# A change to a kernel

A Trainium2 kernel in raw Bass. Each change is traced through the code before it is run; then its result is given, and at the end why.

## The inputs

From the reference program:

~~~python
kernel_name = 'mk_gnn_ffn_d4_gnn_r16_d9afd5'
~~~

The reference program's inputs, by name, type and shape:

~~~text
x: float32 [625, 512]
src: int32 [20000]
dst: int32 [20000]
edge_type_32: int32 [20000]
edge_weight: float32 [20000]
edge_weight1: float32 [20000, 1]
L0_gnn_weight: float32 [8, 512, 512]
L0_gnn_bias: float32 [512]
L0_ffn_Wg: float32 [512, 16]
L0_ffn_bg: float32 [16]
L0_ffn_We: float32 [16, 512, 512]
L0_ffn_be: float32 [16, 512]
L1_gnn_W_conv: float32 [512, 128]
L1_gnn_b_conv: float32 [128]
L1_gnn_W_lin: float32 [128, 512]
L1_gnn_b_lin: float32 [512]
L1_ffn_gate_weight: float32 [1, 512, 8]
L1_ffn_experts: float32 [8, 512, 512]
L2_gnn_bases: float32 [8, 512, 512]
L2_gnn_w_comp: float32 [32, 8]
L2_gnn_h_bias: float32 [512]
L2_ffn_W_ih: float32 [4, 2048, 512]
L2_ffn_W_hh: float32 [4, 2048, 512]
L2_ffn_b_ih: float32 [4, 2048]
L2_ffn_b_hh: float32 [4, 2048]
L2_ffn_W_sel: float32 [4, 1536]
L2_ffn_b_sel: float32 [4]
L3_gnn_W1: float32 [512, 1024]
L3_gnn_att_src1: float32 [4, 256]
L3_gnn_att_dst1: float32 [4, 256]
L3_gnn_b1: float32 [1024]
L3_gnn_W2: float32 [1024, 1024]
L3_gnn_att_src2: float32 [4, 256]
L3_gnn_att_dst2: float32 [4, 256]
L3_gnn_b2: float32 [1024]
L3_gnn_fcW: float32 [1024, 512]
L3_gnn_fcb: float32 [512]
L3_ffn_r_w1: float32 [512, 128]
L3_ffn_r_b1: float32 [128]
L3_ffn_r_w2: float32 [128, 3]
L3_ffn_r_b2: float32 [3]
L3_ffn_wq0: float32 [512, 512]
L3_ffn_wk0: float32 [512, 512]
L3_ffn_wv0: float32 [512, 512]
L3_ffn_wo0: float32 [512, 512]
L3_ffn_wq1: float32 [512, 512]
L3_ffn_wk1: float32 [512, 256]
L3_ffn_wv1: float32 [512, 256]
L3_ffn_wo1: float32 [512, 512]
L3_ffn_wq2: float32 [512, 512]
L3_ffn_wk2: float32 [512, 64]
L3_ffn_wv2: float32 [512, 64]
L3_ffn_wo2: float32 [512, 512]
~~~

## The kernel

This version passes the check below. Parts that the changes do not touch are left out, as marked.

~~~python
from contextlib import ExitStack
import concourse.bass as bass
from concourse import mybir
from concourse.alu_op_type import AluOpType as ALU
F32 = mybir.dt.float32
F16 = mybir.dt.float16
BF16 = mybir.dt.bfloat16
U32 = mybir.dt.uint32
I32 = mybir.dt.int32
ACT = mybir.ActivationFunctionType
X_AXIS = mybir.AxisListType.X
RMAX = bass.bass_isa.ReduceOp.absmax
N = 625
D = 512
R = 125
NT = N // R
KC = D // 128
# ... lines 18 to 25 left out
    B = Buffers()
    B.I = I
    def sb(name, shape, dt):
        return ctx.enter_context(nc.sbuf_tensor(name, shape, dt))
    def sem(name):
        return ctx.enter_context(nc.semaphore(name))
    B.x = sb("x", [R, NT, D], F32)
    B.xn_full = sb("xn", [128, NT * D], F32)
    B.xn = B.xn_full[0:R, :].rearrange("p (j d) -> p j d", j=NT)
    B.xnT = sb("xnT", [128, KC * N], F32)
    B.ident = sb("ident", [128, 128], F32)
    B.iota_h = sb("iota_h", [R, N], F16)
    B.iota_f = sb("iota_f", [R, N], F32)
    B.ones = sb("ones", [128, 128], F32)
    B.zero = sb("zero", [128, 512], BF16)
    B.srci = sb("srci", [R, ET], I32)
    B.w = sb("w", [R, ET], F32)
    B.srcf = sb("srcf", [R, ET], F32)
    B.dstf = sb("dstf", [R, ET], F32)
    B.cnt = sb("cnt", [R, NT, N], F32)
    B.wdeg = sb("wdeg", [R, NT], F32)
    B.stats = sb("ln_stats_sb", [R, NT, 6], F32)
    B.mv = sb("ln_mv", [R, NT, 2], F32)
    B.var = sb("ln_var_sb", [R, NT], F32)
    B.root = sb("ln_root", [R, NT], F32)
    B.rstd = sb("ln_rstd_sb", [R, NT], F32)
    B.bank = [ctx.enter_context(nc.psum_tensor(f"bank{i}", [128, 512], F32)) for i in range(8)]
    B.ln_stats, B.ln_aggr, B.ln_rstd, B.ln_norm, B.ln_turn, B.ln_xnT, B.ln_var, B.ln_sqrt = [
        sem(n) for n in ("ln_stats", "ln_aggr", "ln_rstd", "ln_norm", "ln_turn", "ln_xnT", "ln_var", "ln_sqrt")]
    B.ln_calls = 0
    return B
def load_constants(nc, B):
    I = B.I
    with ExitStack() as ctx:
        loaded = ctx.enter_context(nc.semaphore("const_loaded"))
        block = ctx.enter_context(nc.Block())
        @block.sync
        def _(sp):
            sp.dma_start(B.x[:], I["x"].rearrange("(j p) d -> p j d", p=R)).then_inc(loaded, 16)
            sp.dma_start(B.ident[:], I["c_ident"]).then_inc(loaded, 16)
            sp.wait_ge(loaded, 32)
        @block.vector
        def _(dve):
            nc.vector.memset(B.ones[:], 1.0)
            nc.vector.memset(B.zero[:], 0.0)
        @block.gpsimd
        def _(pool):
            nc.gpsimd.iota(B.iota_f[:], [[1, N]], base=0, channel_multiplier=0,
                           allow_small_or_imprecise_dtypes=True)
            nc.gpsimd.iota(B.iota_h[:], [[1, N]], base=0, channel_multiplier=0,
                           allow_small_or_imprecise_dtypes=True)
# ... lines 77 to 107 left out
        def _(pe):
            for j in range(NT):
                pe.wait_ge(B.ln_norm, base + j + 1)
                for c in range(KC):
                    t = nc.tensor.transpose(B.bank[j][:, c * R:(c + 1) * R],
                                            B.xn[:, j, c * 128:(c + 1) * 128], B.ident[0:R, 0:R])
                t.then_inc(B.ln_turn, 1)
        @block.scalar
        def _(act):
            act.wait_ge(B.ln_var, call + 1)
            nc.scalar.activation(B.root[:], B.var[:], ACT.Sqrt).then_inc(B.ln_sqrt, 1)
            for j in range(NT):
                act.wait_ge(B.ln_turn, base + j + 1)
                nc.scalar.copy(B.xnT[:].rearrange("p (c n) -> p c n", c=KC)[:, :, j * R:(j + 1) * R],
                               B.bank[j][:, 0:KC * R].rearrange("p (c n) -> p c n", c=KC)).then_inc(B.ln_xnT, 1)
def count_edges(nc, ctx, B):
    I = B.I
    def sb(name, shape, dt):
        return here.enter_context(nc.sbuf_tensor(name, shape, dt))
    def sem(name):
        return nc.alloc_semaphore(name)
    (loaded, cast, wsplit, hot_ready, hot_used, wcols, done) = [
        sem("cnt_" + n) for n in "loaded cast wsplit hot_ready hot_used wcols done".split()]
    evac = sem("cnt_evac")
    S = N + 3
# ... lines 133 to 139 left out
        block = here.enter_context(nc.Block())
# ... lines 141 to 143 left out
        def _(sp):
            for dst, name in ((B.srci, "src"), (dsti, "dst"), (B.w, "edge_weight")):
                sp.dma_start(dst[:], I[name].rearrange("(p k) -> p k", p=R)).then_inc(loaded, 16)
# ... lines 147 to 195 left out
def chebyshev(nc, ctx, B):
    I = B.I
    K = I["L0_gnn_weight"].shape[0]
    def sb(name, shape, dt):
        return here.enter_context(nc.sbuf_tensor(name, shape, dt))
    def sem(name):
        return nc.alloc_semaphore(name)
# ... lines 203 to 206 left out
    w_loaded = (w_loaded0, w_loaded1)
    xnT = B.xnT[:].rearrange("p (c n) -> p c n", c=KC)
    with ExitStack() as here:
        wk = sb("cheb_w", [128, 2, KC, D], F32)
        bias = sb("cheb_bias", [1, D], F32)
# ... lines 212 to 219 left out
        block = here.enter_context(nc.Block())
        @block.sync
        def _(sp):
            sp.dma_start(bias[:], I["L0_gnn_bias"].rearrange("(a d) -> a d", a=1)).then_inc(bias_loaded, 16)
            for i, k in enumerate(reversed(range(K))):
                if i >= 2:
                    sp.wait_ge(w_used, i - 1)
                sp.dma_start(wk[:, i % 2], I["L0_gnn_weight"][k].rearrange("(c p) n -> p c n", p=128)
                             ).then_inc(w_loaded[i % 2], 16)
# ... lines 229 to 276 left out
        def _(act):
            act.wait_ge(dinv_step, 3)
            nc.scalar.activation(root[:], deg[:], ACT.Sqrt).then_inc(root_done, 1)
# ... lines 280 to 322 left out
def route_expert(nc, ctx, B):
    I = B.I
    EX = I["L0_ffn_Wg"].shape[1]
    def sb(name, shape, dt):
        return here.enter_context(nc.sbuf_tensor(name, shape, dt))
    def sem(name):
        return nc.alloc_semaphore(name)
# ... lines 330 to 333 left out
    xnT = B.xnT[:].rearrange("p (c n) -> p c n", c=KC)
    with ExitStack() as here:
# ... lines 336 to 344 left out
        score = sb("route_score", [1, EX], F32)
        total_e = sb("route_total_e", [1, 1], F32)
        inv = sb("route_inv", [1, 1], F32)
        best = sb("route_best", [1, 8], F32)
        pick = sb("route_pick", [1, 8], U32)
        gate = sb("route_gate", [1, 1], F32)
        gates = sb("route_gates", [R, 1], F32)
        block = here.enter_context(nc.Block())
# ... lines 353 to 386 left out
        def _(act):
            act.wait_ge(top_step, 4)
            nc.scalar.activation(score[:], logit[:], ACT.Exp, bias=neg_top[:], accum_out=total_e[:]
                                 ).then_inc(exp_done, 1)
# ... lines 391 to 413 left out
def gcn(nc, ctx, B):
    I = B.I
    H = I["L1_gnn_W_conv"].shape[1]
    def sb(name, shape, dt):
        return here.enter_context(nc.sbuf_tensor(name, shape, dt))
    def sem(name):
        return nc.alloc_semaphore(name)
    (loaded, deg_step, root_done, rsqrt_step, h_done, h_scaled, h_stored, idx_kept, hot_ready,
     hot_used, agg_done, agg_kept, bias_ready, bias_done, out_done) = [sem("gcn_" + n) for n in (
         "loaded deg_step root_done rsqrt_step h_done h_scaled h_stored idx_kept hot_ready "
         "hot_used agg_done agg_kept bias_ready bias_done out_done").split()]
# ... lines 425 to 427 left out
    xnT = B.xnT[:].rearrange("p (c n) -> p c n", c=KC)
    with ExitStack() as here:
# ... lines 430 to 442 left out
        hot = sb("gcn_hot", [R, 2, N], F32)
        aggT = sb("gcn_aggT", [H, N], F32)
        block = here.enter_context(nc.Block())
        @block.sync
        def _(sp):
            sp.dma_start(wc[:], I["L1_gnn_W_conv"].rearrange("(c p) h -> p c h", p=128)).then_inc(loaded, 16)
            sp.dma_start(wl[:], I["L1_gnn_W_lin"]).then_inc(loaded, 16)
            sp.dma_start(bc[:], I["L1_gnn_b_conv"].rearrange("(h a) -> h a", a=1)).then_inc(loaded, 16)
            sp.dma_start(bl[:], I["L1_gnn_b_lin"].rearrange("(a d) -> a d", a=1)).then_inc(loaded, 16)
            sp.wait_ge(h_scaled, NT)
            sp.dma_start(h_dram.rearrange("(j p) h -> p j h", p=R), h[:]).then_inc(h_stored, 16)
# ... lines 454 to 466 left out
        def _(dve):
# ... lines 468 to 481 left out
            def hots(k, b):
# ... lines 483 to 511 left out
        def _(act):
            act.wait_ge(deg_step, 3)
            nc.scalar.activation(root[:], deg[:], ACT.Sqrt).then_inc(root_done, 1)
# ... lines 515 to 549 left out
def choose_experts(nc, ctx, B):
    I = B.I
# ... lines 552 to 554 left out
    def sb(name, shape, dt):
        return here.enter_context(nc.sbuf_tensor(name, shape, dt))
    def sem(name):
        return nc.alloc_semaphore(name)
    (g_loaded, w_loaded0, w_loaded1, logit_done, step, sum_done, gates_ready, gatesT_done, pick_step, taken_ready,
     taken_done, prod_done, added) = [sem("choose_" + n) for n in (
         "g_loaded w_loaded0 w_loaded1 logit_done step sum_done gates_ready gatesT_done pick_step taken_ready "
         "taken_done prod_done added").split()]
    w_loaded = (w_loaded0, w_loaded1)
    xnT = B.xnT[:].rearrange("p (c n) -> p c n", c=KC)
# ... lines 565 to 579 left out
        block = here.enter_context(nc.Block())
# ... lines 581 to 686 left out
def relational(nc, ctx, B):
    with nc.sbuf_tensor("rel_largest", [128, L2_BASES + 2], F32) as largest:
        B.largest = largest
# ... lines 690 to 695 left out
def relational_rows(nc, ctx, B):
    I = B.I
    NB = I["L2_gnn_bases"].shape[0]
# ... lines 699 to 704 left out
    def sb(name, shape, dt):
        return here.enter_context(nc.sbuf_tensor(name, shape, dt))
    def sem(name):
        return nc.alloc_semaphore(name)
    (comp_loaded, mix_ready, filled, kept_v, kept_a, last_stored, base_looked) = [sem("rel_" + n) for n in (
        "comp_loaded mix_ready filled kept_v kept_a last_stored base_looked").split()]
    w_loaded = [sem(f"rel_w_loaded{b}") for b in range(NB)]
# ... lines 712 to 715 left out
    B.rel_h = nc.dram_tensor("rel_h", (N * NR, D), F32, kind="Internal").ap()
    xnT = B.xnT[:].rearrange("p (c n) -> p c n", c=KC)
# ... lines 718 to 731 left out
        same = sb("rel_same", [128, GROUP], F32)
        mix = sb("rel_mix", [128, GROUP, NR], F32)
        ho = sb("rel_h_sb", [128, 3, Q, D], F32)
        block = here.enter_context(nc.Block())
# ... lines 736 to 887 left out
BUFS = 4
def relational_sum(nc, ctx, B):
    I = B.I
    NR = I["c_w_compT"].shape[1]
    NB = L2_BASES
    def sb(name, shape, dt):
        return here.enter_context(nc.sbuf_tensor(name, shape, dt))
    def sem(name):
        return nc.alloc_semaphore(name)
# ... lines 897 to 902 left out
    with ExitStack() as here:
        et = sb("sum_et", [R, ET], I32)
        norm = sb("sum_norm", [R, ET], F32)
        bias = sb("sum_bias", [1, D], F32)
# ... lines 907 to 911 left out
        hot = sb("sum_hot", [R, BUFS, N], F16)
        mx = sb("sum_mx", [128, 3], F32)
        mxa = sb("sum_mxa", [128, 3], F32)
        bound = sb("sum_bound", [128, 1], F32)
        expo = sb("sum_expo", [128, 1], I32)
        code = sb("sum_code", [128, 2], I32)
        bits = sb("sum_bits", [128, 2], I32)
        scale, inv = bits[0:R, 0:1].bitcast(F32), bits[0:R, 1:2].bitcast(F32)
        block = here.enter_context(nc.Block())
        @block.sync
        def _(sp):
            sp.dma_start(et[:], I["edge_type_32"].rearrange("(p k) -> p k", p=R)).then_inc(loaded, 16)
            sp.dma_start(norm[:], I["edge_weight1"].rearrange("(p k) a -> p (k a)", p=R)).then_inc(loaded, 16)
            sp.dma_start(bias[:], I["L2_gnn_h_bias"].rearrange("(a d) -> a d", a=1)).then_inc(loaded, 16)
# ... lines 926 to 1000 left out
        def _(act):
            act.wait_ge(norm_ready, 1)
            with act.Fori(0, ET // SLOTS) as g:
                for i in range(SLOTS):
# ... lines 1005 to 1010 left out
                    nc.scalar.activation(parts[:, i % BUFS, 0, :], rows[:, i, :], ACT.Copy,
                                         scale=norm[:, bass.ds(k, 1)]).then_inc(hi_ready, 1)
# ... lines 1013 to 1033 left out
CELLS = 4
# ... lines 1035 to 1042 left out
PIECES = 16
# ... lines 1044 to 1049 left out
def lstm(nc, ctx, B):
    with ExitStack() as here:
        def sb(name, shape, dt):
            return here.enter_context(nc.sbuf_tensor("lstm_" + name, shape, dt))
        L = Buffers()
        L.raw = sb("w", [128, BLOCKS + SHIFT, 512], F32)
        L.inv = sb("inv_scale", [128, 1], F32)
# ... lines 1057 to 1063 left out
def lstm_inputs(nc, ctx, B, L):
    I = B.I
    def sb(name, shape, dt):
        return here.enter_context(nc.sbuf_tensor("xg_" + name, shape, dt))
    def sem(name):
        return nc.alloc_semaphore("xg_" + name)
    (b_loaded, w_bias, bias_step, bias_stored, counts_kept, done, hi_ready, rest_ready, mid_ready, lo_ready, lx_done,
     lx_kept, lx_stored, max_step, max_all, scale_step, scale_ready, high_ready, low_ready) = [sem(n) for n in (
         "b_loaded w_bias bias_step bias_stored counts_kept done hi_ready rest_ready mid_ready lo_ready lx_done "
         "lx_kept lx_stored max_step max_all scale_step scale_ready high_ready low_ready").split()]
    w_loaded = [sem(f"w_loaded{i}") for i in range(2)]
    piece_loaded = [sem(f"piece_loaded{i}") for i in range(PIECES)]
    stored = [sem(f"stored{i}") for i in range(4)]
    GROUPS = GATES * 4
    TILES = GROUPS * NT
    PER = BLOCKS // PIECES
    B.xg = nc.dram_tensor("lstm_xg", (GROUPS, STEPS, 3, 512), BF16, kind="Internal").ap()
    B.bias = nc.dram_tensor("lstm_bias", (GROUPS, 3, 512), BF16, kind="Internal").ap()
    B.lx = nc.dram_tensor("lstm_lx", (STEPS, CELLS), F32, kind="Internal").ap()
    B.cnt_kept = nc.dram_tensor("lstm_cnt", (R, NT, N), F32, kind="Internal").ap()
    xnT = B.xnT[:].rearrange("p (c n) -> p c n", c=KC)
# ... lines 1085 to 1090 left out
    split = L.raw[:].bitcast(F16).rearrange("p n (a k) -> p n a k", a=2)
    with ExitStack() as here:
        w = sb("w", [128, 2, KC, 512], F32)
        ws = sb("ws", [128, KC, CELLS], F32)
        bs = sb("bs", [1, CELLS], F32)
        lx = sb("lx_sb", [R, NT, CELLS], F32)
        mx = sb("mx", [128, PIECES], F32)
        mx1 = sb("mx1", [128, 1], F32)
        mxa = sb("mxa", [128, 1], F32)
        expo = sb("expo", [128, 1], I32)
        code = sb("code", [128, 2], I32)
        bits = sb("bits", [128, 2], I32)
        scale = bits[:, 0:1].bitcast(F32)
        block = here.enter_context(nc.Block())
# ... lines 1105 to 1252 left out
def lstm_steps(nc, ctx, B, L):
    I = B.I
    def sb(name, shape, dt):
        return here.enter_context(nc.sbuf_tensor("step_" + name, shape, dt))
    def sem(name):
        return nc.alloc_semaphore("step_" + name)
# ... lines 1259 to 1270 left out
    score = B.bank[4][0:1, 0:8]
    halves = [(c, a) for c in range(KC) for a in range(2)]
    with ExitStack() as here:
# ... lines 1274 to 1280 left out
        pick = sb("pick", [1, 8], U32)
# ... lines 1282 to 1287 left out
        block = here.enter_context(nc.Block())
# ... lines 1289 to 1291 left out
        def _(sp):
            def load(k, slot):
                for a in range(3):
                    sp.dma_start(xg[16 * a:16 * a + 16, bass.ds(slot * XG_CHUNK, XG_CHUNK), :],
                                 B.xg[:, bass.ds(k * XG_CHUNK, XG_CHUNK), a, :]).then_inc(xg_loaded, 16)
# ... lines 1297 to 1312 left out
        def _(pool):
            def keep(t, n):
                pool.wait_ge(h_ready, n)
                nc.gpsimd.tensor_copy(L.h[:, bass.ds(t * 4, 4)], state[:, 4:8]).then_inc(h_kept, 1)
            keep(0, 1)
            with pool.Fori(1, STEPS) as t:
                keep(t, t + 1)
# ... lines 1320 to 1495 left out
        def _(pe):
            for m in range(NT):
                for c in range(KC):
                    last = nc.tensor.transpose(B.bank[m][0:R, c * 128:(c + 1) * 128], h[:, m * R:(m + 1) * R, c],
                                               B.ident[:])
                last.then_inc(turned, 1)
# ... lines 1502 to 1510 left out
HEADS = 4
HID = 256
HH = HEADS * HID
def graph_attention(nc, ctx, B):
    I = B.I
    with ExitStack() as here:
        def sb(name, shape, dt):
            return here.enter_context(nc.sbuf_tensor(name, shape, dt))
# ... lines 1519 to 1525 left out
        xnT = B.xnT[:].rearrange("p (c n) -> p c n", c=KC)
# ... lines 1527 to 1531 left out
def add_self_loops(nc, ctx, B, G):
    loaded, looped = [nc.alloc_semaphore("loops_" + n) for n in ("loaded", "looped")]
    with nc.Block() as block:
        @block.sync
        def _(sp):
            sp.dma_start(G.sel[:], B.I["c_sel4"].rearrange("h (a r) -> h a r", a=HEADS)).then_inc(loaded, 16)
            sp.wait_ge(loaded, 16)
# ... lines 1539 to 1546 left out
def gat_layer(nc, ctx, B, G, layer, inT, kc):
    I = B.I
    def sb(name, shape, dt):
        return here.enter_context(nc.sbuf_tensor(f"gat{layer}_" + name, shape, dt))
    def sem(name):
        return nc.alloc_semaphore(f"gat{layer}_" + name)
    (w_loaded, v_loaded, h_done, h_kept, step, a_ready, aT_done, aT_ready, row_done, e_ready, leaked, masked, top_ready,
     exp_ready, p_ready, p_turned, pT_kept_a, pT_kept_v, out_done, scaled, kept) = [sem(n) for n in (
         "w_loaded v_loaded h_done h_kept step a_ready aT_done aT_ready row_done e_ready leaked masked top_ready "
         "exp_ready p_ready p_turned pT_kept_a pT_kept_v out_done scaled kept").split()]
    with ExitStack() as here:
        w = sb("w", [128, kc, HH], F32)
        att = sb("att", [R, 2, HH], F32)
        bias = sb("bias", [R, HH], F32)
# ... lines 1561 to 1569 left out
        pT = sb("pT", [R, 2, NT, R], F32)
        total = sb("total", [R, 4], F32)
        inv = sb("inv", [R, 4], F32)
        res = sb("res", [R, 2, HID], F32)
        block = here.enter_context(nc.Block())
        TILES = [(hd, m) for hd in range(HEADS) for m in range(NT)]
        M = len(TILES)
# ... lines 1577 to 1587 left out
        def _(pe):
# ... lines 1589 to 1610 left out
            def turn(i):
# ... lines 1612 to 1641 left out
        def _(act):
# ... lines 1643 to 1657 left out
            def expo(i):
                act.wait_ge(top_ready, 2 * i + 2)
                if i >= 2:
                    act.wait_ge(p_turned, i - 1)
                nc.scalar.activation(p[:, i % 2, :], em[:, i % 2, :], ACT.Exp, bias=neg_top[:, i % 2:i % 2 + 1]
                                     ).then_inc(exp_ready, 1)
            def keep_turned(i):
                act.wait_ge(p_turned, i + 1)
                if i >= 2:
                    act.wait_ge(out_done, i - 1)
                nc.scalar.copy(pT[:, i % 2, 0:4, :].rearrange("p t r -> p (t r)"), B.bank[4][0:R, 0:500]
                               ).then_inc(pT_kept_a, 1)
# ... lines 1670 to 1685 left out
        def _(dve):
# ... lines 1687 to 1705 left out
            def row_max(i):
                dve.wait_ge(masked, i + 1)
                if i >= 2:
                    dve.wait_ge(exp_ready, i - 1)
                nc.vector.tensor_reduce(top[:, i % 2:i % 2 + 1], em[:, i % 2, :], X_AXIS, ALU.max).then_inc(top_ready, 1)
# ... lines 1711 to 1713 left out
            def weigh(i):
                hd, m = TILES[i]
                dve.wait_ge(exp_ready, i + 1)
                nc.vector.tensor_tensor_reduce(p[:, i % 2, :], p[:, i % 2, :], B.cnt[:, m, :], 1.0, 0.0, ALU.mult,
                                               ALU.add, total[:, i % 4:i % 4 + 1]).then_inc(p_ready, 1)
            def keep_turned(i):
                dve.wait_ge(p_turned, i + 1)
                if i >= 2:
                    dve.wait_ge(out_done, i - 1)
                nc.vector.tensor_copy(pT[:, i % 2, 4, :], B.bank[5][0:R, 0:R]).then_inc(pT_kept_v, 1)
            def finish(i):
                hd, m = TILES[i]
                s = slice(i % 4, i % 4 + 1)
                dve.wait_ge(p_ready, i + 1)
                nc.vector.tensor_scalar(total[:, s], total[:, s], 1e-16, None, ALU.add).then_inc(step, 1)
                dve.wait_ge(step, 2 * NT + 2 * i + 1)
                nc.vector.reciprocal(inv[:, s], total[:, s]).then_inc(step, 1)
                dve.wait_ge(step, 2 * NT + 2 * i + 2)
                dve.wait_ge(out_done, i + 1)
                if i >= 2:
                    dve.wait_ge(kept, i - 1)
                nc.vector.scalar_tensor_tensor(out=res[:, i % 2, :], in0=B.bank[6 + i % 2][0:R, 0:HID],
                                               scalar=inv[:, s], in1=bias[:, hd * HID:(hd + 1) * HID],
                                               op0=ALU.mult, op1=ALU.add).then_inc(scaled, 1)
            leak(0)
            for i in range(M + 3):
# ... lines 1740 to 1745 left out
                if 2 <= i <= M + 1:
                    keep_turned(i - 2)
# ... lines 1748 to 1750 left out
        def _(pool):
            for i, (hd, m) in enumerate(TILES):
                pool.wait_ge(leaked, i + 1)
                if i >= 2:
                    pool.wait_ge(exp_ready, i - 1)
                nc.gpsimd.tensor_tensor(em[:, i % 2, :], leaky[:, i % 2, :], G.absent[:, m, :], ALU.add
                                        ).then_inc(masked, 1)
def gat_turn(nc, ctx, B, G, layer):
    turned, kept_a, kept_v = [nc.alloc_semaphore(f"gat_turn{layer}_{n}")
                              for n in ("turned", "kept_a", "kept_v")]
    C = HH // 128
    with nc.Block() as block:
        @block.tensor
        def _(pe):
            for c in range(C):
# ... lines 1766 to 1768 left out
                for m in range(NT):
                    b = 2 * (c % 4)
                    o = B.bank[b][:, m * R:(m + 1) * R] if m < 4 else B.bank[b + 1][:, 0:R]
                    last = nc.tensor.transpose(o, G.out[:, m, c * 128:(c + 1) * 128], B.ident[0:R, 0:R])
                last.then_inc(turned, 1)
        @block.scalar
        def _(act):
            for c in range(C):
                act.wait_ge(turned, c + 1)
                nc.scalar.copy(G.outT[:, c, 0:500], B.bank[2 * (c % 4)][:, 0:500]).then_inc(kept_a, 1)
        @block.vector
        def _(dve):
            for c in range(C):
                dve.wait_ge(turned, c + 1)
                nc.vector.tensor_copy(G.outT[:, c, 500:N], B.bank[2 * (c % 4) + 1][:, 0:R]).then_inc(kept_v, 1)
def gat_head(nc, ctx, B, G):
    I = B.I
    loaded, done = [nc.alloc_semaphore("fc_" + n) for n in ("loaded", "done")]
    C = HH // 128
    with ExitStack() as here:
        w = here.enter_context(nc.sbuf_tensor("fc_w", [128, C, D], F32))
        bias = here.enter_context(nc.sbuf_tensor("fc_bias", [1, D], F32))
        block = here.enter_context(nc.Block())
        @block.sync
        def _(sp):
            sp.dma_start(w[:], I["L3_gnn_fcW"].rearrange("(c p) n -> p c n", p=128)).then_inc(loaded, 16)
            sp.dma_start(bias[:], I["L3_gnn_fcb"].rearrange("(a d) -> a d", a=1)).then_inc(loaded, 16)
        @block.tensor
        def _(pe):
            pe.wait_ge(loaded, 32)
            for m in range(NT):
                nc.tensor.matmul(B.bank[m][0:R, :], B.ones[0:1, 0:R], bias[:], start=True, stop=False)
                for c in range(C):
                    last = nc.tensor.matmul(B.bank[m][0:R, :], G.outT[:, c, m * R:(m + 1) * R], w[:, c, :],
                                            start=False, stop=(c == C - 1))
                last.then_inc(done, 1)
        @block.vector
        def _(dve):
            for m in range(NT):
                dve.wait_ge(done, m + 1)
                nc.vector.tensor_tensor(B.x[:, m, :], B.x[:, m, :], B.bank[m][0:R, :], ALU.add)
AH = 8
DK = D // AH
KV = (8, 4, 1)
def routed_attention(nc, ctx, B):
    I = B.I
    NK = len(KV)
    def sb(name, shape, dt):
# ... lines 1817 to 1834 stand in the diff
        r2 = sb("r2", [128, NK], F32)
        rb2 = sb("rb2", [1, NK], F32)
        total = sb("total", [128, KC], F32)
        mean = sb("mean", [128, KC], F32)
        hidden = sb("hidden", [128, 1], F32)
        logit = sb("logit", [1, 8], F32)
        top = sb("top", [1, 8], F32)
        neg_top = sb("neg_top", [1, 1], F32)
# ... lines 1843 to 1864 stand in the diff
            sp.dma_start(r1[:], I["L3_ffn_r_w1"].rearrange("(c p) n -> p c n", p=128)).then_inc(r_loaded, 16)
# ... lines 1866 to 1878 stand in the diff
            nc.vector.tensor_reduce(total[:], xnT, X_AXIS, ALU.add).then_inc(mean_step, 1)
            dve.wait_ge(mean_step, 2)
            nc.vector.tensor_scalar(mean[:], total[:], 1.0 / N, None, ALU.mult).then_inc(mean_step, 1)
            dve.wait_ge(logit_done, 1)
            nc.vector.tensor_copy(logit[:, 0:NK], B.bank[1][0:1, 0:NK]).then_inc(pick_step, 1)
            dve.wait_ge(pick_step, 1)
            nc.vector.max(top[:], logit[:]).then_inc(pick_step, 1)
            dve.wait_ge(pick_step, 2)
            nc.vector.tensor_scalar(neg_top[:], top[:, 0:1], -1.0, None, ALU.mult).then_inc(pick_step, 1)
# ... lines 1888 to 1967 stand in the diff
            nc.scalar.activation(hidden[:], B.bank[0][:, 0:1], ACT.Relu, bias=rb1[:]).then_inc(hidden_ready, 1)
            act.wait_ge(pick_step, 3)
# ... lines 1970 to 2007 stand in the diff
            pe.wait_ge(mean_step, 3)
            for c in range(KC):
                last = nc.tensor.matmul(B.bank[0][:, 0:1], r1[:, c, :], mean[:, c:c + 1], start=(c == 0),
                                        stop=(c == KC - 1))
            last.then_inc(hidden_done, 1)
# ... lines 2013 to 2103 stand in the diff
            if stage is not count_edges:
# ... lines 2105 to 2111 stand in the diff
    out["c_ident"] = np.eye(128, dtype=np.float32)
    out["c_w_compT"] = np.ascontiguousarray(out.pop("L2_gnn_w_comp").T)
    out["c_same16"] = np.tile(np.eye(16, dtype=np.float32), (8, 1))
    out["c_sel4"] = np.kron(np.eye(4, dtype=np.float32), np.ones((1, 125), np.float32))
    order = [1, 2, 0, 3]
    w = out.pop("L2_ffn_W_ih").reshape(4, 4, 4, 4, 32, 4, 128)[:, order]
    out["c_w_ih"] = np.ascontiguousarray(w.transpose(1, 2, 6, 5, 0, 3, 4).reshape(16, 128, 4, 512))
    w = out.pop("L2_ffn_W_hh").reshape(4, 4, 4, 4, 32, 4, 4, 32)[:, order]
    out["c_w_hh"] = np.ascontiguousarray(w.transpose(0, 5, 7, 6, 2, 1, 3, 4).reshape(4, 128, 16, 512))
    for name in ("b_ih", "b_hh"):
        b = out.pop("L2_ffn_" + name).reshape(4, 4, 4, 4, 32)[:, order]
        out["c_" + name] = np.ascontiguousarray(b.transpose(1, 2, 0, 3, 4).reshape(16, 512))
    rows = np.zeros((128, 4, 128), np.float32)
    for n in range(16):
# ... lines 2126 to 2131 stand in the diff
    out["c_w_sel_state"] = np.ascontiguousarray(np.concatenate([c, h], 2))
    out["c_w_sel_x"] = np.ascontiguousarray(w[:, 1024:].reshape(4, 4, 128).transpose(2, 1, 0))
    return out
def kernel(**inputs):
    import numpy as _np
    import concourse.bacc as _bacc
    from concourse import mybir as _mybir
    from concourse.bass_utils import run_bass_kernel_spmd as _run
    nc = _bacc.Bacc("TRN2", target_bir_lowering=False, num_devices=1)
    arrays, aps = {}, {}
    for name, a in lay_out(inputs).items():
        arrays[f"in_{name}"] = a
        aps[name] = nc.dram_tensor(f"in_{name}", a.shape, _mybir.dt.from_np(a.dtype), kind="ExternalInput").ap()
    out = nc.dram_tensor("out_0", (625, 512), _mybir.dt.from_np(_np.dtype("float32")), kind="ExternalOutput").ap()
    program(nc, aps, out)
    r = _run(nc, [arrays], core_ids=[0])
    return r.results[0]["out_0"]
~~~

## The check

Each version is built for the chip and then run in the instruction-level simulator with its race detector on. The run must end, and the outputs must be finite and agree with the reference within bounds. A version can fail by a data race, a semaphore race, a deadlock, NaN or inf, wrong values, a read of memory that it has not written, or a refusal by the build. The simulator fills memory that was never written with NaN and refuses most reads of bytes that still belong to an earlier tile. The race detector takes semaphore waits and drains, with what follows from them, as order. Queue order serves between TensorE's matmuls and transposes, except in the row-tile case below; on another engine it does not order a compute instruction's write after an earlier compute instruction's read, whatever the distance. It also counts as data races, when nothing orders them, two engines on one PSUM bank and 32-partition quadrant, reads included; two matmuls from different row tiles of one tiling mode into one bank and quadrant; and two Pool instructions in which different Q7 cores both read or both write the same 16 partitions, the cores being counted from each operand's start partition. A wait on an engine's compute instruction covers its earlier compute instructions. Most reads of SBUF or PSUM bytes last written under another tensor's name are refused, padding included.

## Change 1, to the kernel above

~~~diff
--- before.py
+++ after.py
@@ -1817,18 +1817,25 @@
         return here.enter_context(nc.sbuf_tensor("att_" + name, shape, dt))
     def sem(name):
         return nc.alloc_semaphore("att_" + name)
-    (r_loaded, mean_step, hidden_done, hidden_ready, logit_done, pick_step, exp_done, hot_ready, hot_wide,
-     hot_kept, w_mixed, added, qk_done, qk_kept, v_done, v_kept, s_done, max_step, max_ready, exp_ready, inv_step,
-     inv_ready, p_ready, p_turned, pT_kept_a, pT_kept_v, o_done, o_kept, out_done) = [sem(n) for n in (
-         "r_loaded mean_step hidden_done hidden_ready logit_done pick_step exp_done hot_ready hot_wide "
-         "hot_kept w_mixed added qk_done qk_kept v_done v_kept s_done max_step max_ready exp_ready inv_step "
-         "inv_ready p_ready p_turned pT_kept_a pT_kept_v o_done o_kept out_done").split()]
-    STAGES = 3
-    w_loaded = [sem(f"w_loaded{i}") for i in range(STAGES)]
+    (r_loaded, mean_step, hidden_done, hidden_ready, logit_done, pick_step, exp_done, picked, wq_loaded, wk_loaded,
+     wv_loaded, wo_loaded, qk_done, qk_kept, qk_tail_kept, v_done, v_kept, s_done, max_step, max_ready, exp_ready,
+     p_turned, pT_kept_a, pT_kept_v, o_done, inv_ready, o_kept, o_turned, oT_kept, out_done, added,
+     out_stored) = [sem(n) for n in (
+         "r_loaded mean_step hidden_done hidden_ready logit_done pick_step exp_done picked wq_loaded wk_loaded "
+         "wv_loaded wo_loaded qk_done qk_kept qk_tail_kept v_done v_kept s_done max_step max_ready exp_ready "
+         "p_turned pT_kept_a pT_kept_v o_done inv_ready o_kept o_turned oT_kept out_done added "
+         "out_stored").split()]
     xnT = B.xnT[:].rearrange("p (c n) -> p c n", c=KC)
-    PAIRS = [(w, i) for w in "qkvo" for i in range(NK)]
-    TILES = [(hd, m) for hd in range(AH) for m in range(NT)]
+    TILES = [(hd, m) for m in range(NT) for hd in range(AH)]
     M = len(TILES)
+    P_SLOTS = 3
+    def score_big(i):
+        return B.bank[2 * (i % 2)][0:R, 0:500]
+    def score_tail(i):
+        return B.bank[2 * (i % 2) + 1][0:R, 0:R]
+    turn_big = B.bank[4][0:R, 0:500]
+    turn_tail = B.bank[5][0:R, 0:R]
+    sums = B.bank[6][0:R, 0:DK + 1]
     with ExitStack() as here:
         r1 = sb("r1", [128, KC, 128], F32)
         rb1 = sb("rb1", [128, 1], F32)
@@ -1843,22 +1850,20 @@
         score = sb("score", [1, 8], F32)
         best = sb("best", [1, 8], F32)
         pick = sb("pick", [1, 8], U32)
-        pickf = sb("pickf", [1, 1], F32)
-        hot = sb("hot", [1, NK], F32)
-        hots = sb("hots", [128, NK], F32)
-        wstage = sb("wstage", [128, STAGES, KC, D], F32)
-        wmix = sb("wmix", [128, 4, KC, D], F32)
+        wk = sb("wk", [128, KC, D], F32)
+        wq = sb("wq", [128, KC, D], F32)
+        wv = sb("wv", [128, KC, D], F32)
+        wo = sb("wo", [128, KC, D], F32)
         qT = sb("qT", [128, KC, N], F32)
         kT = sb("kT", [128, KC, N], F32)
-        v = sb("v", [R, NT, D], F32)
+        v = sb("v", [R, NT, AH, DK + 1], F32)
         mx = sb("mx", [R, 2, 2], F32)
         nmx = sb("nmx", [R, 2], F32)
-        p = sb("p", [R, 2, N], F32)
-        s2 = sb("s2", [R, 2, 2], F32)
-        ssum = sb("ssum", [R, 2], F32)
-        inv = sb("inv", [R, 2], F32)
-        pT = sb("pT", [R, 2, NT, N], F32)
-        oT = sb("oT", [128, KC, N], F32)
+        p = sb("p", [R, P_SLOTS, N], F32)
+        pT = sb("pT", [R, 2, NT, R], F32)
+        inv = sb("inv", [R, 4], F32)
+        o = sb("o", [R, 2, D], F32)
+        oT = sb("oT", [128, 2, KC, R], F32)
         block = here.enter_context(nc.Block())
         @block.sync
         def _(sp):
@@ -1866,13 +1871,19 @@
             sp.dma_start(rb1[:], I["L3_ffn_r_b1"].rearrange("(p a) -> p a", a=1)).then_inc(r_loaded, 16)
             sp.dma_start(r2[:], I["L3_ffn_r_w2"]).then_inc(r_loaded, 16)
             sp.dma_start(rb2[:], I["L3_ffn_r_b2"].rearrange("(a d) -> a d", a=1)).then_inc(r_loaded, 16)
-            for n, (w, i) in enumerate(PAIRS):
-                width = KV[i] * DK if w in "kv" else D
-                if n >= STAGES:
-                    sp.wait_ge(w_mixed, n - STAGES + 1)
-                sp.dma_start(wstage[:, n % STAGES, :, 0:width],
-                             I[f"L3_ffn_w{w}{i}"].rearrange("(c p) n -> p c n", p=128)
-                             ).then_inc(w_loaded[n % STAGES], 16)
+            sp.wait_ge(picked, 1)
+            e = sp.value_load(pick[0:1, 0:1], min_val=0, max_val=NK - 1)
+            def load(name, dst, loaded):
+                sp.dma_start(dst[:], I[name].rearrange("e (c p) n -> p (e c) n", p=128)[:, bass.ds(e * KC, KC), :]
+                             ).then_inc(loaded, 16)
+            load("c_wk", wk, wk_loaded)
+            load("c_wq", wq, wq_loaded)
+            load("c_wv", wv, wv_loaded)
+            load("c_wo", wo, wo_loaded)
+            for m in range(NT):
+                sp.wait_ge(added, m + 1)
+                sp.dma_start(B.out_rows[:, m, :], B.x[:, m, :]).then_inc(out_stored, 16)
+            sp.wait_ge(out_stored, 16 * NT)
         @block.vector
         def _(dve):
             nc.vector.memset(logit[:], -BIG).then_inc(mean_step, 1)
@@ -1888,80 +1899,54 @@
             dve.wait_ge(exp_done, 1)
             nc.vector.max(best[:], score[:]).then_inc(pick_step, 1)
             dve.wait_ge(pick_step, 4)
-            nc.vector.max_index(pick[:], best[:], score[:]).then_inc(pick_step, 1)
-            dve.wait_ge(pick_step, 5)
-            nc.vector.tensor_copy(pickf[:], pick[:, 0:1]).then_inc(pick_step, 1)
-            dve.wait_ge(pick_step, 6)
-            nc.vector.tensor_scalar(hot[:], B.iota_f[0:1, 0:NK], pickf[:], None, ALU.is_equal).then_inc(hot_ready, 1)
-            dve.wait_ge(hot_wide, 1)
-            nc.vector.tensor_copy(hots[:], B.bank[2][:, 0:NK]).then_inc(hot_kept, 1)
-            dve.wait_ge(hot_kept, 1)
-            for n, (w, i) in enumerate(PAIRS):
-                dve.wait_ge(w_loaded[n % STAGES], 16 * (n // STAGES + 1))
-                kv = KV[i] if w in "kv" else AH
-                if i > 0:
-                    dve.wait_ge(w_mixed, n)
-                rep = AH // kv
-                for c in range(KC):
-                    whole = wmix[:, n // NK, c, :].rearrange("p (g r d) -> p g r d", g=kv, r=rep)
-                    heads = wstage[:, n % STAGES, c, 0:kv * DK].rearrange("p (g d) -> p g d", g=kv)
-                    for r in range(rep):
-                        out = whole[:, :, r, :]
-                        if i == 0:
-                            last = nc.vector.tensor_scalar(out, heads, hots[:, 0:1], None, ALU.mult)
-                        else:
-                            last = nc.vector.scalar_tensor_tensor(out=out, in0=heads, scalar=hots[:, i:i + 1],
-                                                                  in1=out, op0=ALU.mult, op1=ALU.add)
-                last.then_inc(w_mixed, 1)
+            nc.vector.max_index(pick[:], best[:], score[:]).then_inc(picked, 1)
+            nc.vector.memset(v[:, :, :, DK:DK + 1], 1.0).then_inc(v_kept, 1)
             for n in range(2 * KC):
                 dve.wait_ge(qk_done, n + 1)
-                dst = (qT, kT)[n // KC]
-                b = 2 * (n % 2)
-                nc.vector.tensor_copy(dst[:, n % KC, 500:N], B.bank[b + 1][:, 0:R]).then_inc(v_kept, 1)
+                dst = (kT, qT)[n // KC]
+                nc.vector.tensor_copy(dst[:, n % KC, 500:N], B.bank[2 * (n % 2) + 1][:, 0:R]).then_inc(qk_tail_kept, 1)
             for m in range(NT):
                 dve.wait_ge(v_done, m + 1)
-                nc.vector.tensor_copy(v[:, m, :], B.bank[4 + m % 4][0:R, :]).then_inc(v_kept, 1)
+                nc.vector.tensor_copy(v[:, m, :, 0:DK], B.bank[4 + m % 4][0:R, :].rearrange("p (h d) -> p h d", h=AH)
+                                      ).then_inc(v_kept, 1)
             def row_max(i):
-                b, s = 2 * (i % 2), slice(i % 2, i % 2 + 1)
+                j = i % 2
                 dve.wait_ge(s_done, i + 1)
-                nc.vector.tensor_reduce(mx[:, i % 2, 0:1], B.bank[b][0:R, 0:500], X_AXIS, ALU.max).then_inc(max_step, 1)
-                nc.vector.tensor_reduce(mx[:, i % 2, 1:2], B.bank[b + 1][0:R, 0:R], X_AXIS, ALU.max
-                                        ).then_inc(max_step, 1)
+                nc.vector.tensor_reduce(mx[:, j, 0:1], score_big(i), X_AXIS, ALU.max).then_inc(max_step, 1)
+                nc.vector.tensor_reduce(mx[:, j, 1:2], score_tail(i), X_AXIS, ALU.max).then_inc(max_step, 1)
                 dve.wait_ge(max_step, 2 * i + 2)
-                nc.vector.tensor_scalar(nmx[:, s], mx[:, i % 2, 0:1], mx[:, i % 2, 1:2], -(DK ** -0.5), ALU.max,
+                nc.vector.tensor_scalar(nmx[:, j:j + 1], mx[:, j, 0:1], mx[:, j, 1:2], -(DK ** -0.5), ALU.max,
                                         ALU.mult).then_inc(max_ready, 1)
-            def normalize(i):
-                s = slice(i % 2, i % 2 + 1)
-                dve.wait_ge(exp_ready, i + 1)
-                nc.vector.tensor_tensor(ssum[:, s], s2[:, i % 2, 0:1], s2[:, i % 2, 1:2], ALU.add).then_inc(inv_step, 1)
-                dve.wait_ge(inv_step, 2 * i + 1)
-                nc.vector.reciprocal(inv[:, s], ssum[:, s]).then_inc(inv_step, 1)
-                dve.wait_ge(inv_step, 2 * i + 2)
-                nc.vector.tensor_scalar(p[:, i % 2, :], p[:, i % 2, :], inv[:, s], None, ALU.mult).then_inc(p_ready, 1)
             def keep_turned(i):
+                dve.wait_ge(p_turned, i + 1)
+                if i >= 2:
+                    dve.wait_ge(o_done, i - 1)
+                nc.vector.tensor_copy(pT[:, i % 2, 4, :], turn_tail).then_inc(pT_kept_v, 1)
+            def keep_sums(i):
                 hd, m = TILES[i]
-                dve.wait_ge(p_turned, i + 1)
-                if hd >= 2:
-                    dve.wait_ge(o_done, hd - 1)
-                nc.vector.tensor_copy(pT[:, hd % 2, 4, m * R:(m + 1) * R], B.bank[5][0:R, 0:R]).then_inc(pT_kept_v, 1)
-            def keep_out(hd):
-                dve.wait_ge(o_done, hd + 1)
-                lo = DK * (hd % 2)
-                nc.vector.tensor_copy(oT[lo:lo + DK, hd // 2, 500:N], B.bank[7][lo:lo + DK, 0:R]).then_inc(o_kept, 1)
-            for i in range(M + 2):
-                if i >= 2:
-                    keep_turned(i - 2)
-                    if (i - 2) % NT == 1 and i - 2 > NT:
-                        keep_out((i - 2) // NT - 1)
-                if 1 <= i <= M:
-                    normalize(i - 1)
+                s = slice(i % 4, i % 4 + 1)
+                dve.wait_ge(o_done, i + 1)
+                nc.vector.reciprocal(inv[:, s], sums[:, DK:DK + 1]).then_inc(inv_ready, 1)
+                if m >= 2 and hd == 0:
+                    dve.wait_ge(o_turned, m - 1)
+                dve.wait_ge(inv_ready, i + 1)
+                nc.vector.tensor_scalar(o[:, m % 2, hd * DK:(hd + 1) * DK], sums[:, 0:DK], inv[:, s], None, ALU.mult
+                                        ).then_inc(o_kept, 1)
+            def add_out(m):
+                dve.wait_ge(out_done, m + 1)
+                nc.vector.tensor_tensor(B.x[:, m, :], B.x[:, m, :], B.bank[7][0:R, :], ALU.add).then_inc(added, 1)
+            row_max(0)
+            row_max(1)
+            for i in range(M + 1):
                 if i < M:
-                    row_max(i)
-            keep_out(AH - 1)
-            for m in range(NT):
-                dve.wait_ge(out_done, m + 1)
-                nc.vector.tensor_tensor(B.x[:, m, :], B.x[:, m, :], B.bank[m % 4][0:R, :], ALU.add
-                                        ).then_inc(added, 1)
+                    keep_turned(i)
+                if i + 2 < M:
+                    row_max(i + 2)
+                if i >= 1:
+                    keep_sums(i - 1)
+                if i >= AH and i % AH == 6:
+                    add_out(i // AH - 1)
+            add_out(NT - 1)
         @block.scalar
         def _(act):
             act.wait_ge(hidden_done, 1)
@@ -1970,38 +1955,35 @@
             nc.scalar.activation(score[:], logit[:], ACT.Exp, bias=neg_top[:]).then_inc(exp_done, 1)
             for n in range(2 * KC):
                 act.wait_ge(qk_done, n + 1)
-                dst = (qT, kT)[n // KC]
+                dst = (kT, qT)[n // KC]
                 nc.scalar.copy(dst[:, n % KC, 0:500], B.bank[2 * (n % 2)][:, 0:500]).then_inc(qk_kept, 1)
             def expo(i):
-                b = 2 * (i % 2)
+                j = i % 2
                 act.wait_ge(max_ready, i + 1)
-                if i >= 2:
-                    act.wait_ge(p_turned, i - 1)
-                    act.wait_ge(inv_step, 2 * (i - 2) + 1)
-                nc.scalar.activation(p[:, i % 2, 0:500], B.bank[b][0:R, 0:500], ACT.Exp, bias=nmx[:, i % 2:i % 2 + 1],
-                                     scale=DK ** -0.5, accum_out=s2[:, i % 2, 0:1])
-                nc.scalar.activation(p[:, i % 2, 500:N], B.bank[b + 1][0:R, 0:R], ACT.Exp,
-                                     bias=nmx[:, i % 2:i % 2 + 1], scale=DK ** -0.5, accum_out=s2[:, i % 2, 1:2]
+                if i >= P_SLOTS:
+                    act.wait_ge(p_turned, i - P_SLOTS + 1)
+                nc.scalar.activation(p[:, i % P_SLOTS, 0:500], score_big(i), ACT.Exp, bias=nmx[:, j:j + 1], scale=DK ** -0.5)
+                nc.scalar.activation(p[:, i % P_SLOTS, 500:N], score_tail(i), ACT.Exp, bias=nmx[:, j:j + 1], scale=DK ** -0.5
                                      ).then_inc(exp_ready, 1)
             def keep_turned(i):
-                hd, m = TILES[i]
                 act.wait_ge(p_turned, i + 1)
-                if hd >= 2:
-                    act.wait_ge(o_done, hd - 1)
-                nc.scalar.copy(pT[:, hd % 2, 0:4, m * R:(m + 1) * R],
-                               B.bank[4][0:R, 0:500].rearrange("p (t r) -> p t r", t=4)).then_inc(pT_kept_a, 1)
-            def keep_out(hd):
-                act.wait_ge(o_done, hd + 1)
-                lo = DK * (hd % 2)
-                nc.scalar.copy(oT[lo:lo + DK, hd // 2, 0:500], B.bank[6][lo:lo + DK, 0:500]).then_inc(o_kept, 1)
-            for i in range(M + 2):
                 if i >= 2:
-                    keep_turned(i - 2)
-                    if (i - 2) % NT == 1 and i - 2 > NT:
-                        keep_out((i - 2) // NT - 1)
-                if i < M:
-                    expo(i)
-            keep_out(AH - 1)
+                    act.wait_ge(o_done, i - 1)
+                nc.scalar.copy(pT[:, i % 2, 0:4, :].rearrange("p t r -> p (t r)"), turn_big).then_inc(pT_kept_a, 1)
+            def keep_oT(m):
+                act.wait_ge(o_turned, m + 1)
+                if m >= 2:
+                    act.wait_ge(out_done, m - 1)
+                nc.scalar.copy(oT[:, m % 2].rearrange("p c r -> p (c r)"), B.bank[7][:, 0:500]).then_inc(oT_kept, 1)
+            expo(0)
+            expo(1)
+            for i in range(M):
+                keep_turned(i)
+                if i + 2 < M:
+                    expo(i + 2)
+                if i >= AH and i % AH == 2:
+                    keep_oT(i // AH - 1)
+            keep_oT(NT - 1)
         @block.tensor
         def _(pe):
             pe.wait_ge(r_loaded, 64)
@@ -2013,91 +1995,94 @@
             pe.wait_ge(hidden_ready, 1)
             nc.tensor.matmul(B.bank[1][0:1, 0:NK], B.ones[0:1, 0:1], rb2[:], start=True, stop=False)
             nc.tensor.matmul(B.bank[1][0:1, 0:NK], hidden[:], r2[:], start=False, stop=True).then_inc(logit_done, 1)
-            pe.wait_ge(hot_ready, 1)
-            nc.tensor.matmul(B.bank[2][:, 0:NK], B.ones[0:1, :], hot[:], start=True, stop=True).then_inc(hot_wide, 1)
-            pe.wait_ge(hot_kept, 1)
+            pe.wait_ge(wk_loaded, 16)
             for n in range(2 * KC):
-                which, c2 = n // KC, n % KC
-                pe.wait_ge(w_mixed, NK * (which + 1))
+                c2 = n % KC
+                if n == KC:
+                    pe.wait_ge(wq_loaded, 16)
                 if n >= 2:
                     pe.wait_ge(qk_kept, n - 1)
-                    pe.wait_ge(v_kept, n - 1)
+                    pe.wait_ge(qk_tail_kept, n - 1)
                 b = 2 * (n % 2)
                 for c in range(KC):
-                    wt = wmix[:, which, c, c2 * 128:(c2 + 1) * 128]
+                    wt = (wk, wq)[n // KC][:, c, c2 * 128:(c2 + 1) * 128]
                     nc.tensor.matmul(B.bank[b][:, 0:500], wt, xnT[:, c, 0:500], start=(c == 0), stop=(c == KC - 1))
                     last = nc.tensor.matmul(B.bank[b + 1][:, 0:R], wt, xnT[:, c, 500:N], start=(c == 0),
                                             stop=(c == KC - 1))
                 last.then_inc(qk_done, 1)
-            pe.wait_ge(w_mixed, 3 * NK)
+            pe.wait_ge(wv_loaded, 16)
             for m in range(NT):
                 if m >= 4:
-                    pe.wait_ge(v_kept, 2 * KC + m - 3)
+                    pe.wait_ge(v_kept, m - 2)
                 for c in range(KC):
-                    last = nc.tensor.matmul(B.bank[4 + m % 4][0:R, :], xnT[:, c, m * R:(m + 1) * R], wmix[:, 2, c, :],
+                    last = nc.tensor.matmul(B.bank[4 + m % 4][0:R, :], xnT[:, c, m * R:(m + 1) * R], wv[:, c, :],
                                             start=(c == 0), stop=(c == KC - 1))
                 last.then_inc(v_done, 1)
             pe.wait_ge(qk_kept, 2 * KC)
-            pe.wait_ge(v_kept, 2 * KC + NT)
+            pe.wait_ge(qk_tail_kept, 2 * KC)
             def scores(i):
                 hd, m = TILES[i]
-                lo, b = DK * (hd % 2), 2 * (i % 2)
+                lo = DK * (hd % 2)
                 if i >= 2:
                     pe.wait_ge(exp_ready, i - 1)
                 q = qT[lo:lo + DK, hd // 2, m * R:(m + 1) * R]
-                nc.tensor.matmul(B.bank[b][0:R, 0:500], q, kT[lo:lo + DK, hd // 2, 0:500], start=True, stop=True)
-                nc.tensor.matmul(B.bank[b + 1][0:R, 0:R], q, kT[lo:lo + DK, hd // 2, 500:N], start=True, stop=True
+                nc.tensor.matmul(score_big(i), q, kT[lo:lo + DK, hd // 2, 0:500], start=True, stop=True)
+                nc.tensor.matmul(score_tail(i), q, kT[lo:lo + DK, hd // 2, 500:N], start=True, stop=True
                                  ).then_inc(s_done, 1)
             def turn(i):
-                pe.wait_ge(p_ready, i + 1)
+                pe.wait_ge(exp_ready, i + 1)
                 if i >= 1:
                     pe.wait_ge(pT_kept_a, i)
                     pe.wait_ge(pT_kept_v, i)
                 for t in range(NT):
-                    o = B.bank[4][0:R, t * R:(t + 1) * R] if t < 4 else B.bank[5][0:R, 0:R]
-                    last = nc.tensor.transpose(o, p[:, i % 2, t * R:(t + 1) * R], B.ident[0:R, 0:R])
+                    dst = turn_big[:, t * R:(t + 1) * R] if t < 4 else turn_tail
+                    last = nc.tensor.transpose(dst, p[:, i % P_SLOTS, t * R:(t + 1) * R], B.ident[0:R, 0:R])
                 last.then_inc(p_turned, 1)
-            def sum_head(hd):
-                lo = DK * (hd % 2)
-                pe.wait_ge(pT_kept_a, NT * (hd + 1))
-                pe.wait_ge(pT_kept_v, NT * (hd + 1))
-                if hd >= 1:
-                    pe.wait_ge(o_kept, 2 * hd)
+            def sum_values(i):
+                hd, m = TILES[i]
+                pe.wait_ge(pT_kept_a, i + 1)
+                pe.wait_ge(pT_kept_v, i + 1)
+                if i >= 1:
+                    pe.wait_ge(o_kept, i)
                 for t in range(NT):
-                    vt = v[:, t, hd * DK:(hd + 1) * DK]
-                    nc.tensor.matmul(B.bank[6][lo:lo + DK, 0:500], vt, pT[:, hd % 2, t, 0:500], start=(t == 0),
-                                     stop=(t == NT - 1))
-                    last = nc.tensor.matmul(B.bank[7][lo:lo + DK, 0:R], vt, pT[:, hd % 2, t, 500:N],
-                                            start=(t == 0), stop=(t == NT - 1))
+                    last = nc.tensor.matmul(sums, pT[:, i % 2, t, :], v[:, t, hd, :], start=(t == 0),
+                                            stop=(t == NT - 1))
                 last.then_inc(o_done, 1)
+            def turn_out(m):
+                pe.wait_ge(o_kept, AH * (m + 1))
+                if m >= 1:
+                    pe.wait_ge(added, m)
+                for c in range(KC):
+                    last = nc.tensor.transpose(B.bank[7][:, c * R:(c + 1) * R], o[:, m % 2, c * 128:(c + 1) * 128],
+                                               B.ident[0:R, 0:R])
+                last.then_inc(o_turned, 1)
+            def project(m):
+                pe.wait_ge(oT_kept, m + 1)
+                for c in range(KC):
+                    last = nc.tensor.matmul(B.bank[7][0:R, :], oT[:, m % 2, c, :], wo[:, c, :], start=(c == 0),
+                                            stop=(c == KC - 1))
+                last.then_inc(out_done, 1)
             scores(0)
             scores(1)
-            for i in range(M):
-                turn(i)
+            pe.wait_ge(v_kept, NT + 1)
+            pe.wait_ge(wo_loaded, 16)
+            for i in range(M + 1):
+                if i < M:
+                    turn(i)
                 if i + 2 < M:
                     scores(i + 2)
-                if i % NT == 0 and i > 0:
-                    sum_head(i // NT - 1)
-            sum_head(AH - 1)
-            pe.wait_ge(o_kept, 2 * AH)
-            pe.wait_ge(w_mixed, 4 * NK)
-            for m in range(NT):
-                if m >= 4:
-                    pe.wait_ge(added, m - 3)
-                for c in range(KC):
-                    last = nc.tensor.matmul(B.bank[m % 4][0:R, :], oT[:, c, m * R:(m + 1) * R], wmix[:, 3, c, :],
-                                            start=(c == 0), stop=(c == KC - 1))
-                last.then_inc(out_done, 1)
-def store(nc, ctx, B, out):
-    stored = nc.alloc_semaphore("out_stored")
-    with nc.Block() as block:
-        @block.sync
-        def _(sp):
-            sp.dma_start(out.rearrange("(j p) d -> p j d", p=R), B.x[:]).then_inc(stored, 16)
-            sp.wait_ge(stored, 16)
+                if i >= 1:
+                    sum_values(i - 1)
+                if i >= AH and i % AH == 2:
+                    turn_out(i // AH - 1)
+                if i >= AH and i % AH == 4:
+                    project(i // AH - 1)
+            turn_out(NT - 1)
+            project(NT - 1)
 def program(nc, I, out):
     with ExitStack() as ctx:
         B = allocate(nc, ctx, I)
+        B.out_rows = out.rearrange("(j p) d -> p j d", p=R)
         load_constants(nc, B)
         for stage in (count_edges, chebyshev, route_expert, gcn, choose_experts, relational, lstm, graph_attention,
                       routed_attention):
@@ -2105,7 +2090,6 @@
                 layernorm(nc, B)
             with nc.cleanup_on_exit():
                 stage(nc, ctx, B)
-        store(nc, ctx, B, out)
 def lay_out(inputs):
     import numpy as np
     out = {k: np.ascontiguousarray(v) for k, v in inputs.items()}
@@ -2126,6 +2110,9 @@
         rows[n:48:16, n // 4, 32 * (n % 4)] = 1.0
         rows[64 + 3 * n:64 + 3 * n + 3, n // 4, 32 * (n % 4)] = 1.0
     out["c_xg_rows"] = rows
+    for name in "qkvo":
+        ws = [out.pop(f"L3_ffn_w{name}{i}") for i in range(3)]
+        out["c_w" + name] = np.stack([np.repeat(w.reshape(512, -1, 64), 512 // w.shape[1], 1).reshape(512, 512) for w in ws])
     w = out.pop("L2_ffn_W_sel")
     h, c = (w[:, i * 512:(i + 1) * 512].reshape(4, 4, 4, 32).transpose(1, 3, 0, 2).reshape(128, 4, 4)
             for i in range(2))
~~~

### Trace

1. Hunks in order.
- Semaphores: 32 new names in place of 29 plus 3. `TILES` becomes m outer, hd inner. `P_SLOTS = 3`. Views are named on banks 0-3 (scores), 4/5 (turns) and 6 (`sums`, 65 columns).
- Buffers: `wstage`, `wmix`, `hot`, `hots`, `pickf`, `s2` and `ssum` go. `wk`, `wq`, `wv`, `wo`, a `v` of [R,5,8,65], a 3-slot `p`, a small `pT`, `o` and a 2-slot `oT` come.
- SP: it waits `picked`, loads register `e`, issues four dynamic loads and five row-block stores.
- DVE: the mixing is gone. A ones column, `keep_sums` and `add_out` are new.
- ACT: `accum_out` is gone and `keep_oT` is new.
- PE: K comes before Q, and `sum_values`, `turn_out` and `project` are new.
- `store` is removed, `B.out_rows` is added, and `lay_out` stacks weights into `c_wq`, `c_wk`, `c_wv`, `c_wo`.

2. Names. The tuple and the split string hold the same 32 words in the same order, `wq_loaded` before `wk_loaded` in both. Each is used by name, so nothing is swapped.

3. Space. Gone: 24576 + 32768 for the weights, 25000 for `pT`, 10000 for `oT`. New: 4 × 8192 = 32768, `pT` 5000, `o` 4096, `oT` 4000, `p` 7500 against 5000, `v` 10400 against 10240. The total falls sharply.

4. Host layout. For kv=4, w is (512,256); reshape gives (512,4,64), and repeating 512//256 = 2 on axis 1 gives g0 g0 g1 g1. The removed mixing wrote `whole[:, :, r, :]` from head g in a "g r d" order, the same arrangement. For kv=1 the repeat is 8; for q and o it is 1. Each stack is (3,512,512).

5. Dynamic load. In "e (c p) n -> p (e c) n" the e stride is 512·512 and the c stride 128·512, so e = 4c and they merge into 12 blocks. `bass.ds(e * KC, KC)` for e=2 covers 8..11, inside 12. Is `pick` settled when SP reads it? `max_index(...).then_inc(picked, 1)` and `sp.wait_ge(picked, 1)` order that. `value_load` itself has no printed precedent in the kernel; its form looks ordinary.

6. Do the first K matmuls overwrite bank 1 while DVE copies the logits? DVE's copy precedes `pick_step` 1, then the chain to `picked`, SP's DMA, and `pe.wait_ge(wk_loaded, 16)`. Bank 0 was read by ACT before `hidden_ready`. Both are ordered.

7. Q/K phase. n=0..7 use banks 0/1 and 2/3. At n=2 PE waits `qk_kept` 1 and `qk_tail_kept` 1, both for n=0. `(kT, qT)[n // KC]` agrees with `(wk, wq)[n // KC]` on all three engines, and n=4 adds `wq_loaded`.

8. `v_kept` starts with the memset. At m=4 PE waits m-2 = 2: the memset is 1 and the copy of m=0 is 2, so bank 4 has been read. The last wait is NT+1 = 6. The copy writes `0:DK` only, so column 64 keeps 1.0 and all 65 columns are written before `sum_values`.

9. Scores. i%2 equals hd%2 since AH is 8: even i takes row tile 0 and banks 0/1, odd i takes row tile 64 and banks 2/3. Could two row tiles meet in one bank? Never: banks 0/1 see only lo=0 and banks 2/3 only lo=64. `scores(0)` and `scores(1)` are now adjacent across row tiles, both incrementing `s_done`. Can the second increment satisfy the wait for 1? The Trainium skill's TensorE page states that MATMULs start and end strictly in program order and that one increment on the last tile is sound. What remains is how the detector counts such increments.

10. Slots of the softmax. `scores(i)` waits `exp_ready` i-1, so expo(i-2) and, through `max_ready`, the row maxima of i-2 are finished. That covers bank reuse and the same-queue rewrite of `mx` and `nmx`. For `p`, expo(3) waits `p_turned` 1, which is turn(0), the last reader of slot 0; expo(39) waits 37, turn(36), slot 0 again.

11. `pT`: keep_turned(i) on ACT and DVE waits `o_done` i-1, sum_values(i-2). Banks 4/5: turn(i) waits both kept counters at i. After the V phase, bank 4 held m=0 and m=4; turn(0) follows `v_kept` 6.

12. Sums. lhsT is `pT[:, i % 2, t, :]` [125 keys, 125 rows], rhs `v[:, t, hd, :]` [125, 65], output [125,65] in bank 6: one bank, and column 64 is the exponent sum. DVE reads after `o_done` i+1; PE rewrites after `o_kept` i. Is `inv` slot i%4 rewritten safely after the DVE read at i-4? `o_done` i+1 follows PE's wait on `o_kept` i, which covers it. The read of `inv` itself has `dve.wait_ge(inv_ready, i + 1)`.

13. `o` slot m%2: at m=2 (i=16) DVE waits `o_turned` 1, turn_out(0), the reader of slot 0. At m=4 it waits 3. Correct.

14. Bank 7 cycle: turn_out(m) (transposes [125,128] to [128,125]), keep_oT(m) on ACT, project(m), add_out(m). The closing waits are `o_turned` m+1, `oT_kept` m+1, `out_done` m+1, and `added` m+1 before the next turn_out. The `oT` slot waits `out_done` m-1. V's use of bank 7 for m=3 ended before `v_kept` 6. No two engines overlap there. `oT` chunk c holds o columns 128c on, matching the `wo` rows of chunk c.

15. Deadlock. PE iteration 10: turn(10), scores(12), sum_values(9), turn_out(0), needing `o_kept` 8 from keep_sums(7) in DVE iteration 8. ACT iteration 10: keep_turned(10), expo(12), which needs row_max(12) in DVE iteration 10, after scores(12), already issued; then keep_oT(0). PE 12: project(0). DVE 14: add_out(0). PE 18: turn_out(1) needs `added` 1, available. sum_values(i-1) needs keep_sums(i-2) in DVE iteration i-1, whose inputs PE gave in iteration i-1. No cycle.

16. Tail. Blocks 0-3: turn_out at i=10,18,26,34; project at 12,20,28,36; add_out at 14,22,30,38. Block 4 follows each loop. turn_out(4) needs `o_kept` 40 from DVE i=40 and `added` 4 from i=38. ACT's final keep_oT(4) and DVE's add_out(4) match. Every count is reached.

17. Stores. SP waits `added` m+1 and sends `B.x[:, m, :]`; DVE touches other m only. The final wait of 80 covers all five, and `out_rows` covers all 625 rows. The removed `store` leaves no wait behind.

18. Values. exp(scale·s − scale·max) is unnormalised, divided by its own sum after P·V. This is the same softmax up to rounding, and the sum is at least about 1, so the reciprocal is finite.

19. Weighing. No fault was found. The riskiest access is the reuse of bank 7 by PE, ACT and DVE, closed by `pe.wait_ge(added, m)` and `pe.wait_ge(oT_kept, m + 1)`. Residual doubt lies in the adjacent row-tile increments of `s_done` and in the `value_load` form. The forecast is a pass.

Verdict before the run: it passes the check (chance of passing: 86 in 100).

### Result

The version passed the check.

## Why change 1 passed

A near version failed with a data race:

~~~text
PsumBankConflict: PSUM bank conflict (core 0): PE WRITE(bank3) and the earlier PE WRITE(bank3) both use PSUM bank 3, partitions 0-31, and nothing orders them: the earlier instruction is PE instruction #101269 and engine PE is only synchronized with PE instructions through #101251. PSUM collision: two Tensor Engine matmuls from different row tiles (stationary operands at SBUF partitions 0 and 64, tiling mode 64x128) write the same PSUM bank quadrant (partitions 0-124 and 0-124) without ordering. The PE array runs different row tiles of one tiling mode concurrently; on trn2 this is NRT error 1004 (PSUM_COLLISION) at 4 or more fp32 columns per matmul and silently wrong sums at 1-2 columns.
[cut]
~~~

From that version to this one (the hunks that bear on the fault; 9 others are left out):

~~~diff
--- before.py
+++ after.py
@@ -1829,15 +1829,12 @@
     TILES = [(hd, m) for m in range(NT) for hd in range(AH)]
     M = len(TILES)
-    S_SLOTS = 3
+    P_SLOTS = 3
     def score_big(i):
-        return B.bank[i % 3][0:R, 0:500]
+        return B.bank[2 * (i % 2)][0:R, 0:500]
     def score_tail(i):
-        return B.bank[3][0:R, (i % 3) * R:(i % 3 + 1) * R]
-    def turn_big(i):
-        return B.bank[4 + i % 2][0:R, 0:500]
-    def turn_tail(i):
-        return B.bank[3][0:R, 3 * R:4 * R] if i % 2 == 0 else B.bank[6][0:R, 3 * R:4 * R]
-    def sums(i):
-        return B.bank[6][0:R, (i % 3) * (DK + 1):(i % 3 + 1) * (DK + 1)]
+        return B.bank[2 * (i % 2) + 1][0:R, 0:R]
+    turn_big = B.bank[4][0:R, 0:500]
+    turn_tail = B.bank[5][0:R, 0:R]
+    sums = B.bank[6][0:R, 0:DK + 1]
     with ExitStack() as here:
         r1 = sb("r1", [128, KC, 128], F32)
@@ -2026,6 +2024,6 @@
                 hd, m = TILES[i]
                 lo = DK * (hd % 2)
-                if i >= S_SLOTS:
-                    pe.wait_ge(exp_ready, i - S_SLOTS + 1)
+                if i >= 2:
+                    pe.wait_ge(exp_ready, i - 1)
                 q = qT[lo:lo + DK, hd // 2, m * R:(m + 1) * R]
                 nc.tensor.matmul(score_big(i), q, kT[lo:lo + DK, hd // 2, 0:500], start=True, stop=True)
@@ -2068,11 +2066,10 @@
             scores(1)
             pe.wait_ge(v_kept, NT + 1)
-            scores(2)
             pe.wait_ge(wo_loaded, 16)
             for i in range(M + 1):
                 if i < M:
                     turn(i)
-                if i + S_SLOTS < M:
-                    scores(i + S_SLOTS)
+                if i + 2 < M:
+                    scores(i + 2)
                 if i >= 1:
                     sum_values(i - 1)
~~~

The easiest place to break was the scores' PSUM banks. In `scores(i)` the operands start at `lo = DK * (hd % 2)`, so even i uses the row tile at partition 0 and odd i the one at 64. No wait stands between `scores(0)` and `scores(1)`. `score_big` takes `B.bank[2 * (i % 2)]` and `score_tail` takes `B.bank[2 * (i % 2) + 1]`. Because AH is 8, i%2 equals hd%2, so scores of different row tiles never share a bank. `scores(i)` also waits for `exp_ready` i-1, which covers i-2, the bank's last user.

The near version put every score tail into one bank, `B.bank[3][0:R, (i % 3) * R:(i % 3 + 1) * R]`, and waited only for `exp_ready` i-2, which covers i-3. Tails i and i-1 came from different row tiles into bank 3 with no wait that orders them. The message says this: both writes on bank 3, stationary operands at partitions 0 and 64, tiling mode 64x128. The pair is likely the tails of neighbouring scores; of the pair, the message numbers only #101269. Disjoint columns do not help.

The rule is in the check's text, the message and the PSUM page of the Trainium skill: different row tiles of one tiling mode may not write one bank and quadrant unordered. On a chip the message gives error 1004 for tails this wide (not run).

The trace in hindsight. The forecast was right. Step 9 decided it: it asked whether two row tiles could meet in one bank and closed that with the i%2 and hd%2 match. Its words "banks 2/3 only lo=64" hold for the scores, which the step is about, but not for the whole stage: the Q/K matmuls write banks 0-3 from full 128-partition operands. They are kept apart by `pe.wait_ge(qk_kept, 2 * KC)` and `pe.wait_ge(qk_tail_kept, 2 * KC)`, both 8. Step 19 put the greatest risk on bank 7; the near run points to the score banks. The result settles, for the checker, both open doubts: the adjacent `s_done` increments and the `value_load` form. The other counts recomputed agree, the 32 semaphores, `exp_ready`, `p_turned` 37 and the store wait of 80 among them.

To carry over. When a change moves PSUM views of matmuls whose operands alternate between start partitions 0 and 64 in one tiling mode, check for each pair from different row tiles, neighbouring or not, that no wait or drain orders that they use different banks or quadrants; disjoint columns of one bank and quadrant are not enough.
